# A change to a kernel

A Trainium2 kernel in Tile for eight cores. Each change is traced through the code before it is run; then its result is given, and at the end why.

## The inputs

From the reference program:

~~~python
kernel_name = 'mk_seq_preln_d1_jaxref_r4_21166e'
_drawn_inputs = setup_float32
def setup_float32(seed: int=0):
    np.random.seed(seed)
    _w = jnp.asarray
    def _L0_attn_setup():
        import jax, jax.numpy as jnp
        import numpy as np
        N_EMBED = 512
        N_HEAD = 16
        HEAD_DIM = N_EMBED // N_HEAD
        BATCH, SEQ = (2, 512)
        def _rotate_half(t):
            d = t.shape[-1] // 2
            x1, x2 = (t[..., :d], t[..., d:])
            return jnp.concatenate([-x2, x1], axis=-1)
        key = jax.random.key(0)
        k1, k2, k3 = jax.random.split(key, 3)
        x = jax.random.normal(k1, (BATCH, SEQ, N_EMBED), dtype=jnp.float32)
        w_attn = jax.random.normal(k2, (N_EMBED, (N_HEAD + 2) * HEAD_DIM), dtype=jnp.float32) * N_EMBED ** (-0.5)
        w_out = jax.random.normal(k3, (N_EMBED, N_EMBED), dtype=jnp.float32) * N_EMBED ** (-0.5)
        return {'x': x, 'w_attn': w_attn, 'w_out': w_out}
    _L0_attn_in = _L0_attn_setup()
    def _L0_ffn_setup():
        import jax, jax.numpy as jnp
        import numpy as np
        SEQ, BS, D, F, E = (256, 2, 512, 512, 8)
        key = jax.random.key(0)
        ks = jax.random.split(key, 8)
        s = 0.02
        return {'hidden_states': jax.random.normal(ks[0], (SEQ, BS, D), jnp.float32), 'router_w': jax.random.normal(ks[1], (D, E), jnp.float32) * s, 'gate_w': jax.random.normal(ks[2], (E, D, F), jnp.float32) * s, 'up_w': jax.random.normal(ks[3], (E, D, F), jnp.float32) * s, 'down_w': jax.random.normal(ks[4], (E, F, D), jnp.float32) * s, 'shared_gate_w': jax.random.normal(ks[5], (D, F), jnp.float32) * s, 'shared_up_w': jax.random.normal(ks[6], (D, F), jnp.float32) * s, 'shared_down_w': jax.random.normal(ks[7], (F, D), jnp.float32) * s}
    _L0_ffn_in = _L0_ffn_setup()
    _d = {'L0_attn_x': _L0_attn_in['x'], 'L0_attn_w_attn': _L0_attn_in['w_attn'], 'L0_attn_w_out': _L0_attn_in['w_out'], 'L0_ffn_router_w': _L0_ffn_in['router_w'], 'L0_ffn_gate_w': _L0_ffn_in['gate_w'], 'L0_ffn_up_w': _L0_ffn_in['up_w'], 'L0_ffn_down_w': _L0_ffn_in['down_w'], 'L0_ffn_shared_gate_w': _L0_ffn_in['shared_gate_w'], 'L0_ffn_shared_up_w': _L0_ffn_in['shared_up_w'], 'L0_ffn_shared_down_w': _L0_ffn_in['shared_down_w']}
    _x0 = _d['L0_attn_x']
    _d['L0_attn_x'] = jax.random.normal(jax.random.fold_in(jax.random.key(0), 1), (8, 512, 512), dtype=_x0.dtype)
    del _x0
    return _d
def setup_float32(seed=0):
    import zlib
    import numpy as np
    out = dict(_drawn_inputs(seed))
    spreads = {}
    factors = {'L0_ffn_router_w': 2.862,
     'L0_ffn_gate_w': 2.704,
     'L0_ffn_up_w': 2.676,
     'L0_ffn_down_w': 2.676}
    for name, (base, spread) in spreads.items():
        noise = np.random.default_rng([zlib.crc32(name.encode()), seed]).standard_normal(out[name].shape)
        drawn = base * np.exp(spread * noise) if base else spread * noise
        out[name] = jnp.asarray(drawn.astype(out[name].dtype))
    for name, factor in factors.items():
        out[name] = (out[name] * factor).astype(out[name].dtype)
    return out
def setup_inputs():
    return {k: jnp.asarray(v).astype(jnp.bfloat16) for k, v in setup_float32(0).items()}
~~~

## The kernel

This version passes the check below. Parts that the changes do not touch are left out, as marked.

~~~python
import contextlib
import ml_dtypes
import numpy as np
import concourse.bass as bass
import concourse.tile as tile
from concourse import mybir
from concourse.libnrt import PhysicalAddress, get_dma_mask_from_physical, logical_to_physical_core_id
BF = mybir.dt.bfloat16
F32 = mybir.dt.float32
I32 = mybir.dt.int32
I16 = mybir.dt.int16
ACT = mybir.ActivationFunctionType
ALU = mybir.AluOpType
AX = mybir.AxisListType
# ... lines 15 to 23 left out
EPS = 1e-5
# ... lines 25 to 28 left out
def _consts():
# ... lines 30 to 36 left out
    ident = np.eye(128)
    tri = np.triu(np.ones((128, 128)), 1)
    ones = np.ones((128, 128))
# ... lines 40 to 48 left out
    w8 = np.tile(np.tile(8.0 - np.arange(8), 4)[None, :], (128, 1))
# ... lines 50 to 59 left out
    def tile(self, shape, dtype, name, bufs=None):
        i = self.turn[name] = self.turn.get(name, -1) + 1
        b = self.banks[self.names[name][i % len(self.names[name])]]
        if dtype != F32:
            b = b.bitcast(dtype)
        n = int(np.prod(shape[1:]))
        b = b[:, 0:n]
        if len(shape) == 3:
            b = b.rearrange("p (a n) -> p a n", a=shape[1])
        if len(shape) == 4:
            b = b.rearrange("p (a b n) -> p a b n", a=shape[1], b=shape[2])
        return b
def kernel(tc, ins, outs):
# ... lines 73 to 80 left out
    with tc.tile_pool(name="const", bufs=1) as cp, tc.tile_pool(name="wts", bufs=1) as wp, tc.tile_pool(name="keep", bufs=1) as kp, contextlib.ExitStack() as outer:
        hx = cp.tile([128, 8, 512], BF, name="hx")
        x_sb, hs = hx[:, 0:4, :], hx[:, 4:8, :]
        mt = cp.tile([128, matsc.shape[1]], BF, name="mt")
        fc32 = cp.tile([128, f32c.shape[1]], F32, name="fc32")
        sl16 = cp.tile([128, NSLOT], I16, name="sl16")
        wo = wp.tile([128, 4, 512], BF, name="wo")
        wr = wp.tile([128, 4, 8], BF, name="wr")
        wsg, wsu, wsd = (wp.tile([128, 4, 512], BF, name=n) for n in ("wsg", "wsu", "wsd"))
        weg, weu, wed = ([wp.tile([128, 4, 512], BF, name=f"{n}{e}") for e in range(m)] for n, m in (("weg", NE), ("weu", NE), ("wed", EARLY)))
        ident, tri, ones = (mt[:, 128 * i : 128 * (i + 1)] for i in range(3))
# ... lines 92 to 95 left out
        w8 = fc32[:, 128:160].rearrange("p (t e) -> p t e", e=8)
        partid = fc32[:, 160:168]
        mA, mB = fc32[:, 168:169], fc32[:, 169:170]
        eps4, mhalf4 = fc32[:, 170:174], fc32[:, 174:178]
        base = fc32[:, 178:210].rearrange("p (t e) -> p t e", e=8)
        ones8 = fc32[:, 210:218]
        x1 = cp.tile([128, 4, 512], F32, name="x1")
        n2 = cp.tile([128, 2, 4, 512], BF, name="n2")
        n2T = cp.tile([128, 2, 4, 512], BF, name="n2T")
        ob, xs = n2[:, 0, :, :], n2[:, 1, :, :]
        y = n2T[:, 0, :, :]
        qa = kp.tile([128, 9, 512], BF, name="qa")
        qk, attnT = qa[:, 0:5, :], qa[:, 5:9, :]
        S, yT = qa[:, 0:4, :], qa[:].rearrange("p a n -> p (a n)")[:, 2048:4608].rearrange("p (a n) -> p a n", a=4)
        vt = kp.tile([128, 4, 33], BF, name="vt")
        rstd = kp.tile([128, 4], F32, name="rstd")
        rrow = kp.tile([128, 512], F32, name="rrow")
        slotrow = rrow[:].bitcast(I16)[:, 0:512]
        flag = kp.tile([1, 1], F32, name="flag")
        bad = kp.tile([1, 1], I32, name="bad")
# ... lines 116 to 121 stand in the diff
        ohw = kp.tile([128, 4, 8], BF, name="ohw")
        oh = kp.tile([128, 4, 8], BF, name="oh")
# ... lines 124 to 134 stand in the diff
            rs = sp.tile([128, 1], F32, name="rs")
            nc.vector.bn_stats(out=st[:], in_=pw)
            nc.vector.bn_aggr(out=mv[:], in_=st[:])
            nc.vector.tensor_scalar(out=rs[:], in0=mv[:, 1:2], scalar1=EPS, scalar2=None, op0=ALU.add)
            nc.gpsimd.tensor_tensor(out=rs[:], in0=rs[:], in1=mhalf4[:, 0:1], op=ALU.pow)
            return mv, rs
        def ln2_shift(mv, rs, sp):
            nm = sp.tile([128, 1], F32, name="nm")
            nc.gpsimd.tensor_scalar(out=nm[:], in0=mv[:, 0:1], scalar1=rs[:], scalar2=-1.0, op0=ALU.mult, op1=ALU.mult)
            return nm
        def ln2_norm(src, mv, rs, n2f):
            nc.vector.tensor_scalar(out=n2f, in0=src, scalar1=mv[:, 0:1], scalar2=rs[:], op0=ALU.subtract, op1=ALU.mult)
            return n2f
        def ln2(tb, pw, sp):
            mv, rs = ln2_stats(pw, sp)
            nc.vector.tensor_copy(out=x1[:, tb, :], in_=pw)
            n2f = ln2_norm(x1[:, tb, :], mv, rs, G[:, 2, :].bitcast(F32))
            nc.gpsimd.tensor_copy(out=n2[:, 0, tb, :], in_=n2f)
            nc.gpsimd.tensor_tensor(out=n2[:, 1, tb, :], in0=n2f, in1=n2[:, 0, tb, :], op=ALU.subtract)
        def transp(tb, hl, pt, act):
            for dc in range(4):
                nc.tensor.transpose(pt[:, dc, :], n2[:, hl, tb, dc * 128 : (dc + 1) * 128], ident)
            if act:
                nc.scalar.copy(out=n2T[:, hl, :, tb * 128 : tb * 128 + 128], in_=pt[:])
            else:
                nc.vector.tensor_copy(out=n2T[:, hl, :, tb * 128 : tb * 128 + 128], in_=pt[:])
        def shared_gu_mm(qh, fc, p, parts=(0, 1)):
            hsl = slice(qh * 256, qh * 256 + 256)
            for i in parts:
                w = (wsg, wsu)[i]
                for dc in range(4):
                    nc.tensor.matmul(p[:, i, :], lhsT=w[:, dc, fc * 128 : (fc + 1) * 128], rhs=n2T[:, 0, dc, hsl], start=dc == 0, stop=dc == 3)
        def shared_gu_silu(p, sp, g=None):
            g = g if g is not None else sp.tile([128, 256], F32, name="g")
            nc.scalar.activation(out=g[:], in_=p[:, 0, :], func=ACT.Silu)
            return g
        def shared_gu_act(qh, fc, p, sp, g=None):
            g = g if g is not None else shared_gu_silu(p, sp)
            nc.vector.tensor_tensor(out=hs[:, fc, qh * 256 : qh * 256 + 256], in0=g[:], in1=p[:, 1, :], op=ALU.mult)
        def shared_down(tb, dsl, pd):
            for fc in range(4):
                nc.tensor.matmul(pd, lhsT=hs[:, fc, tb * 128 : tb * 128 + 128], rhs=wsd[:, fc, dsl], start=fc == 0, stop=False)
# ... lines 177 to 197 stand in the diff
        def ranks(ppos, base):
            for tb in range(4):
                if base:
                    nc.tensor.matmul(ppos[:, tb, :], lhsT=ones, rhs=base128, start=True, stop=False)
                for t2 in range(tb):
                    nc.tensor.matmul(ppos[:, tb, :], lhsT=ones, rhs=oh[:, t2, :], start=t2 == 0 and not base, stop=False)
                nc.tensor.matmul(ppos[:, tb, :], lhsT=tri, rhs=oh[:, tb, :], start=tb == 0 and not base, stop=True)
        def slots_fast(ppos, sp):
            t1 = sp.tile([128, 4, 8], F32, name="rt1", bufs=1)
            nc.vector.tensor_tensor(out=t1[:], in0=ppos[:], in1=oh[:], op=ALU.mult)
            nc.vector.reduce_sum(out=slot[:], in_=t1[:], axis=AX.X)
        def slots_of(r, sp):
            t1 = sp.tile([128, 4, 8], F32, name="rt1", bufs=1)
            t2 = sp.tile([128, 4], F32, name="rt2", bufs=1)
            nc.vector.tensor_scalar(out=t1[:], in0=r[:], scalar1=0.0, scalar2=None, op0=ALU.is_ge)
            nc.vector.tensor_tensor(out=ohw[:], in0=t1[:], in1=oh[:], op=ALU.mult)
            nc.vector.tensor_scalar(out=t1[:], in0=r[:], scalar1=float(CAP), scalar2=None, op0=ALU.is_lt)
            nc.vector.tensor_tensor(out=ohw[:], in0=t1[:], in1=ohw[:], op=ALU.mult)
            nc.vector.tensor_tensor(out=t1[:], in0=base, in1=r[:], op=ALU.add)
            nc.vector.tensor_tensor(out=t1[:], in0=t1[:], in1=ohw[:], op=ALU.mult)
            nc.vector.reduce_sum(out=slot[:], in_=t1[:], axis=AX.X)
            nc.vector.reduce_sum(out=t2[:], in_=ohw[:], axis=AX.X)
            nc.vector.tensor_scalar(out=t2[:], in0=t2[:], scalar1=-BIG, scalar2=BIG, op0=ALU.mult, op1=ALU.add)
            nc.vector.tensor_tensor(out=slot[:], in0=slot[:], in1=t2[:], op=ALU.add)
        def firsts(pc):
            nc.vector.tensor_tensor_scan(out=first[:, 1:9], data0=ones8, data1=pc, initial=0.0, op0=ALU.mult, op1=ALU.add)
            nc.vector.tensor_scalar(out=nums[:, 8:16], in0=first[0:1, 0:8], scalar1=512.0, scalar2=None, op0=ALU.min)
        def dense_slots(oh, sp):
            t1 = sp.tile([128, 4, 8], F32, name="rt3", bufs=1)
            t2 = sp.tile([128, 8], F32, name="rt4", bufs=1)
            t3 = sp.tile([128, 4], F32, name="rt5", bufs=1)
            nc.vector.tensor_tensor(out=t2[:], in0=first[:, 0:8], in1=base[:, 0, :], op=ALU.subtract)
            nc.vector.tensor_tensor(out=t1[:], in0=t2[:].unsqueeze(1).broadcast_to([128, 4, 8]), in1=oh[:], op=ALU.mult)
            nc.vector.reduce_sum(out=t3[:], in_=t1[:], axis=AX.X)
            nc.vector.tensor_tensor(out=t3[:], in0=t3[:], in1=slot[:], op=ALU.add)
# ... lines 233 to 243 stand in the diff
        def shaped(ap, e, dyn):
            return ap.shape_from_register(nc.tensor.shape_register(e)) if dyn else ap
        def gather(bank, halves=(0, 1), dyn=False):
            for half in halves:
                for dc in range(4):
                    pg = bank(half * 4 + dc)
                    for e in range(half * 4, half * 4 + 4):
                        for tb in range(4):
                            nc.tensor.matmul(shaped(pg[:, e % 4 * CAP : e % 4 * CAP + CAP], e, dyn), lhsT=xs[:, tb, dc * 128 : (dc + 1) * 128], rhs=shaped(G[:, tb, e * CAP : e * CAP + CAP], e, dyn), start=tb == 0, stop=tb == 3)
                    nc.scalar.copy(out=xg[:, dc, half * 512 : half * 512 + 512], in_=pg)
        def slot_rows(prow):
            for tb in range(4):
                for i in range(2):
                    nc.tensor.matmul(prow[:, tb, :], lhsT=dense[:, i, tb : tb + 1].broadcast_to([128, 128]), rhs=ident, start=i == 0, stop=i == 1)
            nc.scalar.copy(out=slotrow, in_=prow.rearrange("p a b -> p (a b)"))
        def build_s():
            for k in range(4):
                nc.vector.tensor_scalar(out=S[:, k, :], in0=slotrow, scalar1=partid[:, k : k + 1], scalar2=None, op0=ALU.is_equal)
        def trouble(pc, sp):
            om = sp.tile([1, 1], F32, name="om", bufs=1)
            nc.vector.reduce_max(out=om[:], in_=pc[0:1, :], axis=AX.X)
            nc.vector.scalar_tensor_tensor(out=om[:], in0=om[:], scalar=float(CAP), in1=flag[:], op0=ALU.is_gt, op1=ALU.add)
            nc.vector.scalar_tensor_tensor(out=om[:], in0=first[0:1, 8:9], scalar=512.0, in1=om[:], op0=ALU.is_gt, op1=ALU.add)
# ... lines 267 to 269 left out
        def load_rest():
            nc.sync.dma_start(out=wo[:], in_=ins["L0_attn_w_out"][:, :].rearrange("(c p) n -> p c n", p=128))
            for t, k in ((wsg, "gate"), (wsu, "up"), (wsd, "down")):
                nc.sync.dma_start(out=t[:], in_=ins[f"L0_ffn_shared_{k}_w"][:, :].rearrange("(c p) n -> p c n", p=128))
            nc.sync.dma_start(out=wr[:], in_=ins["L0_ffn_router_w"][:, :].rearrange("(c p) n -> p c n", p=128))
# ... lines 275 to 280 left out
        with contextlib.ExitStack() as stack:
            sp = outer.enter_context(tc.tile_pool(name="fr", bufs=2))
            stack.enter_context(tc.manual_schedule())
            attn = stack.enter_context(contextlib.ExitStack())
            ap = attn.enter_context(tc.tile_pool(name="att", bufs=1))
            pp = outer.enter_context(tc.tile_pool(name="attp", bufs=1, space=PSUM))
            ring = stack.enter_context(contextlib.ExitStack())
            pr = ring.enter_context(tc.tile_pool(name="ringp", bufs=3, space=PSUM))
            def ps_tile():
                return pr.tile([128, 2, 512], F32, name="ps")
            wa = ap.tile([128, 4, 576], BF, name="wa")
# ... lines 292 to 308 left out
            for _ in range(7):
                pw = ps_tile()
# ... lines 311 to 322 left out
            for tb in range(4):
# ... lines 324 to 327 left out
                st = sp.tile([128, 6], F32, name="st")
# ... lines 329 to 344 left out
            for j, sl in ((1, slice(512, 576)), (0, slice(0, 512))):
                pc = ps_tile()[:, 0, 0 : sl.stop - sl.start]
# ... lines 347 to 356 left out
            pmm = pp.tile([128, 512], F32, name="pzo")
# ... lines 358 to 367 left out
                p = pp.tile([128, 512], F32, name="pm")
# ... lines 369 to 383 left out
            prs = pp.tile([128, 512], F32, name="pzo")
# ... lines 385 to 410 left out
            pv = pp.tile([128, 4, 32], F32, name="pzo")
# ... lines 412 to 417 left out
            def scores(u):
                qh, c, kp = u
# ... lines 420 to 426 left out
                for hp in range(2):
                    nc.scalar.activation(out=pT[:, 2 * hp : 2 * hp + 2, :, :].rearrange("p a b q -> p (a b q)"), in_=pss[hp][:].rearrange("p a q -> p (a q)"), func=ACT.Exp, scale=SCALE)
            def pv(qh, c):
                p = pp.tile([128, 512], F32, name="pzo")
# ... lines 431 to 436 left out
                rz = ap.tile([128, 2, 4], F32, name="rz", bufs=2)
                nc.vector.reciprocal(out=rz[:], in_=o[:, :, :, 32])
                an = ap.tile([128, 2, 128], BF, name="an", bufs=2)
                nc.vector.tensor_tensor(out=an[:].rearrange("p t (h d) -> p t h d", h=4), in0=o[:, :, :, 0:32], in1=rz[:].unsqueeze(3).broadcast_to([128, 2, 4, 32]), op=ALU.mult)
                held["an"] = p, an
            def pv_tr(qh, c, ts, act=False):
                p, an = held["an"]
                tt = p[:].bitcast(BF)[:, 640:896].rearrange("p (t n) -> p t n", t=2)
                for t in ts:
                    nc.tensor.transpose(tt[:, t, :], an[:, t, :], ident)
                o = qh * 256 + ts[0] * 128
                (nc.scalar.copy if act else nc.vector.tensor_copy)(out=attnT[:, c, o : o + 128 * len(ts)], in_=tt[:, ts[0] : ts[-1] + 1, :])
            fill, held = {}, {}
            def at(i, f):
                fill.setdefault(i, []).append(f)
            def rope(c, qh):
                rope_el(c, qh, rope_mm(c, qh))
            def check_sq(c):
                sq = held[c] = ap.tile([128, 512], BF, name=f"sq{c}")
                src = qk[:, c, :]
                nc.gpsimd.tensor_tensor(out=sq[:], in0=src, in1=src, op=ALU.mult)
            def check_max(pn):
                for c in range(5):
                    nc.tensor.matmul(pn[0:32, :], lhsT=sel[:, c, :], rhs=held[c][:], start=c == 0, stop=c == 4)
                mx = held["mx"] = sp.tile([32, 1], F32, name="mx", bufs=1)
                nc.vector.reduce_max(out=mx[:], in_=pn[0:32, :], axis=AX.X)
            def check_flag_mm(pf):
                nc.tensor.matmul(pf[0:1, 0:32], lhsT=held["mx"][:], rhs=ident32[0:32, 0:32], start=True, stop=True)
            def check_flag(pf):
                mr = sp.tile([1, 2], F32, name="mr", bufs=1)
                nc.vector.reduce_max(out=mr[:, 0:1], in_=pf[0:1, 0:16], axis=AX.X)
                nc.vector.tensor_tensor(out=mr[:, 1:2], in0=pf[0:1, 16:17], in1=mr[:, 0:1], op=ALU.mult)
                nc.vector.tensor_scalar(out=flag[:], in0=mr[:, 1:2], scalar1=(SAFE / SCALE) ** 2, scalar2=None, op0=ALU.is_gt)
            def post_out(tb):
                pw = pp.tile([128, 512], F32, name="pm")
                outproj(tb, pw[:])
                held["ln", tb] = ln2_stats(pw[:], sp)
                nc.vector.tensor_copy(out=x1[:, tb, :], in_=pw[:])
            def post_norm(tb):
# ... lines 476 to 487 stand in the diff
                shared_gu_act(qh, fc, p, sp)
            for i, c, qh in ((0, 1, 0), (1, 2, 0), (3, 3, 0), (4, 0, 1), (5, 1, 1), (7, 2, 1), (8, 3, 1)):
                at(i, lambda c=c, qh=qh: rope(c, qh))
            at(0, lambda: tables(1))
            for i, c in ((2, 4), (6, 0), (7, 1), (9, 2), (9, 3)):
                at(i, lambda c=c: check_sq(c))
            at(10, lambda: post_out(0))
            at(11, lambda: post_out(1))
            at(12, lambda: post_norm(0))
# ... lines 497 to 503 stand in the diff
                if i > 8:
                    if i % 2:
                        pv_tr(*units[i - 2][0:2], (0, 1))
                    else:
                        pv(*units[i - 1][0:2])
                for f in fill.get(i, ()):
                    f()
                if 0 < i <= 8 and i % 2 == 0:
                    pv(*units[i - 1][0:2])
                if 1 < i <= 8 and i % 2:
                    pv_tr(*units[i - 2][0:2], (0, 1))
            wus = ap.tile([128, 1], BF, name="wus")
            nc.scalar.activation(out=wus[:], in_=wue[:], func=ACT.Silu)
            pv(1, 3)
# ... lines 518 to 530 stand in the diff
            rw = mp.tile([128, 7, 2], BF, name="rw")
# ... lines 532 to 596 stand in the diff
                    pgu = []
                    for w, n in ((weg, "pg"), (weu, "pu")):
                        p = pp.tile([128, 4, CAP], F32, name=n, bufs=2)
                        for fc in range(4):
                            for dc in range(4):
                                nc.tensor.matmul(shaped(p[:, fc, :], e, dyn), lhsT=w[e][:, dc, fc * 128 : (fc + 1) * 128], rhs=shaped(xg[:, dc, e * CAP : e * CAP + CAP], e, dyn), start=dc == 0, stop=dc == 3)
                        pgu.append(p)
                    g = n2T[:, 1, e % 2, :].rearrange("p (a n) -> p a n", a=4)
                    nc.scalar.activation(out=g, in_=pgu[0][:], func=ACT.Silu)
                    nc.vector.tensor_tensor(out=he[:, e, :, :], in0=g, in1=pgu[1][:], op=ALU.mult)
            def down(dh, pp, start, dyn):
                for e in range(NE):
                    py = [pp.tile([128, CAP], F32, name=f"py{i}") for i in range(2)]
                    for i in range(2):
                        d = (2 * dh + i) * 128
                        for fc in range(4):
                            nc.tensor.matmul(shaped(py[i], e, dyn), lhsT=wed[e][:, fc, d : d + 128], rhs=shaped(he[:, e, fc, :], e, dyn), start=fc == 0, stop=fc == 3)
                    nc.scalar.copy(out=yT[:, 2 * dh, bass.ds(start[0][e], CAP)], in_=py[0])
                    nc.vector.tensor_copy(out=yT[:, 2 * dh + 1, bass.ds(start[1][e], CAP)], in_=py[1])
            def turn(dh, pp):
                for h in range(2):
                    pt = pp.tile([128, 2, 2, 128], BF, name="pt")
                    for k in range(2):
                        for i in range(2):
                            nc.tensor.transpose(pt[:, k, i, :], yT[:, 2 * dh + i, (2 * h + k) * 128 : (2 * h + k + 1) * 128], ident)
                    (nc.scalar.copy if h else nc.vector.tensor_copy)(out=y[:, 2 * h : 2 * h + 2, dh * 256 : dh * 256 + 256], in_=pt[:].rearrange("p k i n -> p k (i n)"))
            def combine_a(dh, tb, pp):
                pa = pp.tile([128, 256], F32, name="pa", bufs=2)
                shared_down(tb, slice(dh * 256, dh * 256 + 256), pa[:])
                return pa
            def combine_b(dh, tb, dst, pp, pa=None):
                dsl = slice(dh * 256, dh * 256 + 256)
                tsl = slice(tb * 128, (tb + 1) * 128)
                new = pa is None
                if new:
                    pa = pp.tile([128, 256], F32, name="pa", bufs=2)
                for k in range(4):
                    nc.tensor.matmul(pa[:], lhsT=S[:, k, tsl], rhs=y[:, k, dsl], start=new and k == 0, stop=k == 3)
                nc.vector.tensor_tensor(out=dst[:, tb, dsl], in0=pa[:], in1=x1[:, tb, dsl], op=ALU.add)
            groups = [list(range(8))]
            chunks = [(dh, tb) for dh in range(2) for tb in range(4)]
            def arm_root(arm):
                lo = arm.logical - arm.logical % 8
                return [PhysicalAddress.from_phys(logical_to_physical_core_id(lo + r, arm.node_id_4), node_id=arm.node_id_4) for r in range(8)]
# ... lines 641 to 659 left out
            def experts(dyn):
                start = load_nums(8, ENG.Activation), load_nums(8, ENG.DVE)
                gate_up(pp, dyn)
                if not dyn:
                    slot_rows(pp.tile([128, 4, 128], F32, name="pa", bufs=2)[:])
                build_s()
                for dh in range(2):
# ... lines 667 to 669 left out
                    for tb in range(4):
                        pa = pas[tb] if tb < 2 else combine_a(dh, tb, pp)
                        combine_b(dh, tb, ob, pp, pa)
                        dsl = slice(dh * 256, dh * 256 + 256)
                        nc.scalar.dma_start(out=out[0, tb * 128 : (tb + 1) * 128, dsl], in_=ob[:, tb, dsl])
            bv = nc.values_load(bad[0:1, 0:1], min_val=0, max_val=1)
            with tc.collective(replica_groups=groups, shared_outs=[rv[:], rw[:]], sems=len(chunks) + 1) as cc:
                with tc.If(bv > 0, preferred_fallthrough_block=False) as cmp:
                    with tc.tile_pool(name="slows", bufs=1) as sp:
                        for c in range(4):
                            for h in range(4):
                                r = slice(h * 32, h * 32 + 32)
                                for qb in range(4):
                                    qsl = slice(qb * 128, qb * 128 + 128)
                                    p1 = pp.tile([128, 512], F32, name="pm")
                                    nc.tensor.matmul(p1[:], lhsT=qk[r, c, qsl], rhs=qk[r, 4, :], start=True, stop=True, tile_position=(h * 32, 0))
                                    m = sp.tile([128, 1], F32, name="m")
                                    nc.vector.reduce_max(out=m[:], in_=p1[:], axis=AX.X)
                                    nm = sp.tile([128, 1], F32, name="nm")
                                    nc.vector.tensor_scalar(out=nm[:], in0=m[:], scalar1=-SCALE, scalar2=None, op0=ALU.mult)
                                    pe = G[:, 0, :].bitcast(F32)
                                    z = sp.tile([128, 1], F32, name="z")
                                    nc.scalar.activation(out=pe[:], in_=p1[:], func=ACT.Exp, scale=SCALE, bias=nm[:], accum_out=z[:])
                                    rzz = sp.tile([128, 1], F32, name="rzz")
                                    nc.vector.reciprocal(out=rzz[:], in_=z[:])
                                    pb = G[:, 1, 0:512]
                                    nc.vector.tensor_scalar(out=pb[:], in0=pe[:], scalar1=rzz[:], scalar2=None, op0=ALU.mult)
                                    pt = pp.tile([128, 4, 128], BF, name="ptt")
                                    for kb in range(4):
                                        nc.tensor.transpose(pt[:, kb, :], pb[:, kb * 128 : (kb + 1) * 128], ident)
                                    ptS = G[:, 1, 512:1024].rearrange("p (a n) -> p a n", a=4)
                                    nc.vector.tensor_copy(out=ptS[:], in_=pt[:])
                                    po = pp.tile([128, 128], F32, name="po")
                                    for kb in range(4):
                                        nc.tensor.matmul(po[r, :], lhsT=vt[:, kb, 0:32], rhs=ptS[:, kb, :], start=kb == 0, stop=kb == 3, tile_position=(0, h * 32))
                                    nc.vector.tensor_copy(out=attnT[r, c, qsl], in_=po[r, :])
                        for tb in range(4):
                            pw = pp.tile([128, 512], F32, name="pm")
                            outproj(tb, pw[:])
                            ln2(tb, pw[:], sp)
                            for hl in range(2):
                                transp(tb, hl, pp.tile([128, 4, 128], BF, name="pm"), False)
                        for qh in range(2):
                            for fc in range(4):
                                p = pp.tile([128, 2, 256], F32, name="pm")
                                shared_gu_mm(qh, fc, p)
                                shared_gu_act(qh, fc, p, sp, shared_gu_silu(p, sp, G[:, 3, 0:512].bitcast(F32)))
# ... lines 717 to 723 stand in the diff
                        make_xs()
                    def route_round(sp, pp):
                        slots_of(rk, sp)
                        build_g()
                        pc = pp.tile([128, 8], F32, name="pc")
                        counts(pc[:], ohw)
                        firsts(pc[:])
                        dense_slots(ohw, sp)
                        gather(lambda k: pp.tile([128, 512], F32, name="pa", bufs=2)[:])
                    with tc.For_i(0, ROUNDS - 1, 1):
                        nc.vector.tensor_scalar(out=rk[:], in0=rk[:], scalar1=-float(CAP), scalar2=None, op0=ALU.add)
                        with tc.tile_pool(name="ovs", bufs=1) as sp:
                            route_round(sp, pp)
                            slot_rows(pp.tile([128, 4, 128], F32, name="pa")[:])
                            build_s()
                            start = load_nums(8, ENG.Activation), load_nums(8, ENG.DVE)
                            gate_up(pp, False)
                            for dh in range(2):
                                down(dh, pp, start, False)
                                turn(dh, pp)
                                for tb in range(4):
                                    combine_b(dh, tb, x1, pp)
                    with tc.tile_pool(name="rss", bufs=1) as sp:
                        nc.vector.tensor_scalar(out=rk[:], in0=rk[:], scalar1=float(CAP * (ROUNDS - 1)), scalar2=None, op0=ALU.add)
# ... lines 748 to 753 left out
~~~

## The check

Each version is built for the chip and then run in the instruction-level simulator with its race detector on. The run must end, and the outputs must be finite and agree with the reference within bounds. A version can fail by a data race, a semaphore race, a deadlock, NaN or inf, wrong values, a read of memory that it has not written, or a refusal by the build. The simulator fills memory that was never written with NaN and refuses most reads of bytes that still belong to an earlier tile. Tile gives a tile its slot at its first write; tiles of one tag take their slots in the order in which the code first writes them, while other ready work may be reordered; a deadlock over slots is found when the kernel is built. The race detector takes semaphore waits and drains, with what follows from them, as order. Queue order serves between TensorE's matmuls and transposes, except in the row-tile case below; on another engine it does not order a compute instruction's write after an earlier compute instruction's read, whatever the distance. It also counts as data races, when nothing orders them, two engines on one PSUM bank and 32-partition quadrant, reads included; two matmuls from different row tiles of one tiling mode into one bank and quadrant; and two Pool instructions in which different Q7 cores both read or both write the same 16 partitions, the cores being counted from each operand's start partition. A wait on an engine's compute instruction covers its earlier compute instructions. Most reads of SBUF or PSUM bytes last written under another tensor's name are refused, padding included.

## Change 1, to the kernel above

~~~diff
--- before.py
+++ after.py
@@ -116,6 +116,9 @@
         sc = kp.tile([128, 4], F32, name="sc")
         slot = kp.tile([128, 4], F32, name="slot")
         rk = kp.tile([128, 4, 8], F32, name="rk")
+        wrc = kp.tile([128, 2, 4, 8], BF, name="wrc")
+        mv23 = kp.tile([128, 2, 2], F32, name="mv23")
+        rs23, nm23, a23, b23, u23 = (kp.tile([128, 2], F32, name=n) for n in ("rs23", "nm23", "a23", "b23", "u23"))
         first = kp.tile([128, 9], F32, name="first")
         nums = kp.tile([1, 16], I32, name="nums")
         dense = kp.tile([128, 2, 4], BF, name="dense")
@@ -124,11 +127,14 @@
         G = kp.tile([128, 4, NSLOT], BF, name="G")
         he = G[:].rearrange("p a n -> p (a n)").rearrange("p (e f s) -> p e f s", e=NE, f=4)
         xg = kp.tile([128, 4, NSLOT], BF, name="xg")
-        def outproj(tb, pw):
+        def outproj(tb, pw, parts=(0, 1)):
             tsl = slice(tb * 128, tb * 128 + 128)
-            for c in range(4):
-                nc.tensor.matmul(pw, lhsT=attnT[:, c, tsl], rhs=wo[:, c, :], start=c == 0, stop=False)
-            nc.tensor.matmul(pw, lhsT=ident, rhs=x_sb[:, tb, :], start=False, stop=True)
+            if 0 in parts:
+                nc.tensor.matmul(pw, lhsT=ident, rhs=x_sb[:, tb, :], start=True, stop=False)
+                for c in range(3):
+                    nc.tensor.matmul(pw, lhsT=attnT[:, c, tsl], rhs=wo[:, c, :], start=False, stop=False)
+            if 1 in parts:
+                nc.tensor.matmul(pw, lhsT=attnT[:, 3, tsl], rhs=wo[:, 3, :], start=False, stop=True)
         def ln2_stats(pw, sp):
             st = sp.tile([128, 6], F32, name="st")
             mv = sp.tile([128, 2], F32, name="mv")
@@ -177,21 +183,27 @@
         def logits(pl, tb):
             for i in range(8):
                 nc.tensor.matmul(pl[:, tb, :], lhsT=n2T[:, i // 4, i % 4, tb * 128 : (tb + 1) * 128], rhs=wr[:, i % 4, :], start=i == 0, stop=i == 7)
-        def route_a(pl, sp, ties):
+        def route_fast(pl, tbs, sp, rs=None):
+            mxl = sp.tile([128, 2], F32, name="mxl", bufs=2)
+            nc.vector.reduce_max(out=mxl[:], in_=pl[:, tbs, :], axis=AX.X)
+            nc.vector.tensor_tensor(out=oh[:, tbs, :], in0=pl[:, tbs, :], in1=mxl[:].unsqueeze(2).broadcast_to([128, 2, 8]), op=ALU.is_equal)
+            if rs is not None:
+                nc.vector.tensor_tensor(out=mxl[:], in0=mxl[:], in1=rs, op=ALU.mult)
+            nc.scalar.activation(out=sc[:, tbs], in_=mxl[:], func=ACT.Tanh, scale=0.5)
+        def sigm(tbs):
+            nc.vector.tensor_scalar(out=sc[:, tbs], in0=sc[:, tbs], scalar1=0.5, scalar2=0.5, op0=ALU.mult, op1=ALU.add)
+        def route_slow(pl, sp):
             mxl = sp.tile([128, 4], F32, name="mxl", bufs=1)
             nc.vector.reduce_max(out=mxl[:], in_=pl[:], axis=AX.X)
             nc.scalar.activation(out=sc[:], in_=mxl[:], func=ACT.Tanh, scale=0.5)
             mxb = mxl[:].unsqueeze(2).broadcast_to([128, 4, 8])
-            if ties:
-                eq = sp.tile([128, 4, 8], F32, name="eq", bufs=1)
-                nc.vector.tensor_tensor(out=eq[:], in0=pl[:], in1=mxb, op=ALU.is_equal)
-                nc.vector.tensor_tensor(out=eq[:], in0=eq[:], in1=w8, op=ALU.mult)
-                em = sp.tile([128, 4], F32, name="em", bufs=1)
-                nc.vector.reduce_max(out=em[:], in_=eq[:], axis=AX.X)
-                nc.vector.tensor_tensor(out=oh[:], in0=em[:].unsqueeze(2).broadcast_to([128, 4, 8]), in1=w8, op=ALU.is_equal)
-            else:
-                nc.vector.tensor_tensor(out=oh[:], in0=pl[:], in1=mxb, op=ALU.is_equal)
-            nc.vector.tensor_scalar(out=sc[:], in0=sc[:], scalar1=0.5, scalar2=0.5, op0=ALU.mult, op1=ALU.add)
+            eq = sp.tile([128, 4, 8], F32, name="eq", bufs=1)
+            nc.vector.tensor_tensor(out=eq[:], in0=pl[:], in1=mxb, op=ALU.is_equal)
+            nc.vector.tensor_tensor(out=eq[:], in0=eq[:], in1=w8, op=ALU.mult)
+            em = sp.tile([128, 4], F32, name="em", bufs=1)
+            nc.vector.reduce_max(out=em[:], in_=eq[:], axis=AX.X)
+            nc.vector.tensor_tensor(out=oh[:], in0=em[:].unsqueeze(2).broadcast_to([128, 4, 8]), in1=w8, op=ALU.is_equal)
+            sigm(slice(0, 4))
         def counts(pc, oh):
             for tb in range(4):
                 nc.tensor.matmul(pc, lhsT=ones, rhs=oh[:, tb, :], start=tb == 0, stop=tb == 3)
@@ -233,11 +245,10 @@
             nc.vector.tensor_copy(out=dense[:, 0, :], in_=t3[:])
             nc.vector.tensor_tensor(out=dense[:, 1, :], in0=t3[:], in1=dense[:, 0, :], op=ALU.subtract)
         def make_xs():
-            nc.gpsimd.tensor_scalar(out=xs[:, 3, :], in0=n2[:, 0, 3, :], scalar1=sc[:, 3:4], scalar2=None, op0=ALU.mult)
-            for tb in range(3):
+            for tb in range(4):
                 nc.scalar.activation(out=xs[:, tb, :], in_=n2[:, 0, tb, :], func=ACT.Copy, scale=sc[:, tb : tb + 1])
-        def build_g():
-            for h in range(2):
+        def build_g(halves=(0, 1)):
+            for h in halves:
                 hsl = slice(h * NSLOT // 2, (h + 1) * NSLOT // 2)
                 for tb in range(4):
                     nc.vector.tensor_scalar(out=G[:, tb, hsl], in0=sl16[:, hsl], scalar1=slot[:, tb : tb + 1], scalar2=None, op0=ALU.is_equal)
@@ -476,12 +487,21 @@
                 n2f = ln2_norm(x1[:, tb, :], *held["ln", tb], ap.tile([128, 512], F32, name="t1", bufs=2)[:])
                 nc.gpsimd.tensor_copy(out=n2[:, 0, tb, :], in_=n2f)
                 nc.gpsimd.tensor_tensor(out=n2[:, 1, tb, :], in0=n2f, in1=n2[:, 0, tb, :], op=ALU.subtract)
-            def post_tr(tb):
-                p = pp.tile([128, 512], F32, name="pm")[:].bitcast(BF).rearrange("p (a c n) -> p a c n", a=2, c=4)
+            def center():
+                p = pp.tile([128, 512], F32, name="pm")
+                for dc in range(4):
+                    nc.tensor.matmul(p[:, 0:8], lhsT=ones, rhs=wr[:, dc, :], start=dc == 0, stop=dc == 3)
+                wc = ap.tile([128, 4, 8], F32, name="wc")
+                nc.vector.scalar_tensor_tensor(out=wc[:], in0=p[:, 0:8].unsqueeze(1).broadcast_to([128, 4, 8]), scalar=-1.0 / 512, in1=wr[:], op0=ALU.mult, op1=ALU.add)
+                nc.gpsimd.tensor_copy(out=wrc[:, 0, :, :], in_=wc[:])
+                nc.gpsimd.tensor_tensor(out=wrc[:, 1, :, :], in0=wc[:], in1=wrc[:, 0, :, :], op=ALU.subtract)
+            def post_tr(tb, p=None):
+                act = p is not None
+                p = (p if act else pp.tile([128, 512], F32, name="pm")[:]).bitcast(BF).rearrange("p (a c n) -> p a c n", a=2, c=4)
                 for hl in range(2):
                     for dc in range(4):
                         nc.tensor.transpose(p[:, hl, dc, :], n2[:, hl, tb, dc * 128 : (dc + 1) * 128], ident)
-                nc.vector.tensor_copy(out=n2T[:, :, :, tb * 128 : tb * 128 + 128], in_=p)
+                (nc.scalar.copy if act else nc.vector.tensor_copy)(out=n2T[:, :, :, tb * 128 : tb * 128 + 128], in_=p)
             def shared_gu(qh, fc):
                 p = pp.tile([128, 2, 256], F32, name="pm")
                 shared_gu_mm(qh, fc, p)
@@ -497,7 +517,9 @@
             at(13, lambda: check_max(pp.tile([128, 512], F32, name="pm")[:]))
             at(13, lambda: post_norm(1))
             at(14, lambda: post_tr(0))
-            at(15, lambda: post_tr(1))
+            at(9, center)
+            at(15, lambda: held.update(o2=pp.tile([128, 512], F32, name="pm")))
+            at(15, lambda: outproj(2, held["o2"][:], (0,)))
             units = [(qh, c, kp) for qh in range(2) for c in range(4) for kp in range(2)]
             for i, u in enumerate(units):
                 scores(u)
@@ -518,13 +540,14 @@
             ring.close()
             pq = outer.enter_context(tc.tile_pool(name="postp", bufs=1, space=PSUM))
             bank = [pq.tile([128, 512], F32, name=f"b{i}")[:] for i in range(6)]
-            bank += [pp.tile([128, 512], F32, name=n)[:] for n in ("pm", "pzo")]
+            pair = [b.rearrange("p (a n) -> p a n", a=2) for b in bank]
+            post_tr(1, bank[3])
+            outproj(3, bank[5], (0,))
+            pv_tr(1, 3, (0,))
+            pv_tr(1, 3, (1,))
+            bank += [held["o2"][:], pp.tile([128, 512], F32, name="pzo")[:]]
             pair = [b.rearrange("p (a n) -> p a n", a=2) for b in bank]
             half = [b.bitcast(BF)[:, 0:512].rearrange("p (c n) -> p c n", c=4) for b in bank]
-            small = [b[:, 0:32].rearrange("p (t e) -> p t e", e=8) for b in bank]
-            shared_gu_mm(0, 0, pair[0])
-            pv_tr(1, 3, (0,), True)
-            pv_tr(1, 3, (1,))
             attn.close()
             mp = outer.enter_context(tc.tile_pool(name="moe", bufs=1))
             rv = mp.tile([128, 7, 4, 512], BF, name="rv")
@@ -532,65 +555,92 @@
             for e in range(EARLY, NE):
                 wed.append(mp.tile([128, 4, 512], BF, name=f"wed{e}"))
                 nc.sync.dma_start(out=wed[e][:], in_=ins["L0_ffn_down_w"][e, :, :].rearrange("(c p) n -> p c n", p=128))
-            shared_gu_act(0, 0, pair[0], sp)
-            outproj(2, bank[4])
-            s2 = ln2_stats(bank[4], sp)
-            nc.scalar.copy(out=x1[:, 2, :], in_=bank[4])
-            d2 = ln2_shift(*s2, sp)
-            outproj(3, bank[5])
-            s3 = ln2_stats(bank[5], sp)
-            nc.scalar.copy(out=x1[:, 3, :], in_=bank[5])
-            d3 = ln2_shift(*s3, sp)
-            shared_gu_mm(0, 1, pair[1])
-            shared_gu_mm(0, 2, pair[2])
-            pl = small[6]
+            pl = bank[4][:, 0:32].rearrange("p (t e) -> p t e", e=8)
+            ppos, pc, pf = bank[4][:, 32:64].rearrange("p (t e) -> p t e", e=8), bank[4][:, 64:72], bank[4][:, 128:256]
+            o = {2: bank[6], 3: bank[5]}
+            raw = G[:, 2:4, :].rearrange("p a (t n) -> p a t n", t=2)
+            rawT = xg[:, 0:2, :].rearrange("p a (c n) -> p a c n", c=4)
+            def stats(tb):
+                st = sp.tile([128, 6], F32, name="st")
+                nc.vector.bn_stats(out=st[:], in_=o[tb])
+                nc.vector.bn_aggr(out=mv23[:, tb - 2, :], in_=st[:])
+                r = rs23[:, tb - 2 : tb - 1]
+                nc.vector.tensor_scalar(out=r, in0=mv23[:, tb - 2, 1:2], scalar1=EPS, scalar2=None, op0=ALU.add)
+                nc.gpsimd.tensor_tensor(out=r, in0=r, in1=mhalf4[:, 0:1], op=ALU.pow)
+            def hi(tb):
+                nc.scalar.copy(out=raw[:, 0, tb - 2, :], in_=o[tb])
+            def lo(tb):
+                nc.vector.tensor_tensor(out=raw[:, 1, tb - 2, :], in0=o[tb], in1=raw[:, 0, tb - 2, :], op=ALU.subtract)
+            def raw_tr(tb, hl, p):
+                for dc in range(4):
+                    nc.tensor.transpose(p[:, dc, :], raw[:, hl, tb - 2, dc * 128 : (dc + 1) * 128], ident)
+                nc.scalar.copy(out=rawT[:, hl, :, (tb - 2) * 128 : (tb - 1) * 128], in_=p)
+            def raw_logits(tb):
+                terms = [(a, b, dc) for a, b in ((0, 0), (1, 0), (0, 1)) for dc in range(4)]
+                for i, (a, b, dc) in enumerate(terms):
+                    nc.tensor.matmul(pl[:, tb, :], lhsT=rawT[:, a, dc, (tb - 2) * 128 : (tb - 1) * 128], rhs=wrc[:, b, dc, :], start=i == 0, stop=i == len(terms) - 1)
+            outproj(2, o[2], (1,))
+            outproj(3, o[3], (1,))
+            hi(2)
+            stats(3)
+            hi(3)
+            lo(2)
             logits(pl, 0)
             logits(pl, 1)
-            f2 = ln2_norm(x1[:, 2, :], *s2, G[:, 0, :].bitcast(F32))
-            nc.scalar.activation(out=n2[:, 0, 2, :], in_=x1[:, 2, :], func=ACT.Identity, scale=s2[1][:], bias=d2[:])
-            nc.gpsimd.tensor_tensor(out=n2[:, 1, 2, :], in0=f2, in1=n2[:, 0, 2, :], op=ALU.subtract)
-            f3 = ln2_norm(x1[:, 3, :], *s3, G[:, 1, :].bitcast(F32))
-            nc.scalar.activation(out=n2[:, 0, 3, :], in_=x1[:, 3, :], func=ACT.Identity, scale=s3[1][:], bias=d3[:])
-            nc.vector.tensor_tensor(out=n2[:, 1, 3, :], in0=f3, in1=n2[:, 0, 3, :], op=ALU.subtract)
-            transp(2, 0, half[0], True)
-            shared_gu_mm(0, 3, pair[3], (0,))
-            transp(3, 0, half[7], True)
-            shared_gu_mm(0, 3, pair[3], (1,))
-            transp(2, 1, half[0], True)
-            transp(3, 1, half[7], False)
-            ths = [shared_gu_silu(pair[fc], sp) for fc in (1, 2)]
-            logits(pl, 2)
-            logits(pl, 3)
-            route_a(pl, sp, False)
-            make_xs()
-            ppos, pc = small[6], bank[6][:, 64:72]
+            shared_gu_mm(0, 0, pair[0], (0,))
+            raw_tr(2, 0, half[7])
+            stats(2)
+            shared_gu_mm(0, 0, pair[0], (1,))
+            lo(3)
+            raw_tr(3, 0, half[2])
+            route_fast(pl, slice(0, 2), sp)
+            shared_gu_mm(0, 1, pair[1], (0,))
+            sigm(slice(0, 2))
+            raw_tr(2, 1, half[7])
+            shared_gu_mm(0, 1, pair[1], (1,))
+            raw_tr(3, 1, half[2])
+            for tb in (2, 3):
+                nc.scalar.copy(out=x1[:, tb, :], in_=o[tb])
+            for tb in (0, 1):
+                nc.gpsimd.tensor_scalar(out=xs[:, tb, :], in0=n2[:, 0, tb, :], scalar1=sc[:, tb : tb + 1], scalar2=None, op0=ALU.mult)
+            shared_gu_mm(0, 2, pair[3], (0,))
+            raw_logits(2)
+            raw_logits(3)
+            route_fast(pl, slice(2, 4), sp, rs23[:])
+            shared_gu_mm(0, 2, pair[3], (1,))
             counts(pc, oh)
             ranks(ppos, True)
-            check_flag_mm(bank[6][:, 128:256])
+            check_flag_mm(pf)
+            sigm(slice(2, 4))
+            nc.vector.tensor_tensor(out=a23[:], in0=rs23[:], in1=sc[:, 2:4], op=ALU.mult)
+            nc.vector.scalar_tensor_tensor(out=b23[:], in0=mv23[:, :, 0], scalar=-1.0, in1=a23[:], op0=ALU.mult, op1=ALU.mult)
+            nc.scalar.activation(out=xs[:, 2, :], in_=x1[:, 2, :], func=ACT.Identity, scale=a23[:, 0:1], bias=b23[:, 0:1])
             nc.vector.tensor_scalar(out=nums[:, 0:8], in0=pc[0:1, :], scalar1=1.0, scalar2=float(CAP), op0=ALU.max, op1=ALU.min)
             slots_fast(ppos, sp)
-            build_g()
-            for fc in (1, 2):
-                shared_gu_act(0, fc, pair[fc], sp, ths[fc - 1])
-            shared_gu_mm(1, 0, pair[0])
-            shared_gu_mm(1, 1, pair[7])
+            build_g((0,))
+            nc.vector.tensor_scalar(out=xs[:, 3, :], in0=x1[:, 3, :], scalar1=a23[:, 1:2], scalar2=b23[:, 1:2], op0=ALU.mult, op1=ALU.add)
+            build_g((1,))
+            nc.vector.scalar_tensor_tensor(out=nm23[:], in0=mv23[:, :, 0], scalar=-1.0, in1=rs23[:], op0=ALU.mult, op1=ALU.mult)
+            for tb in (2, 3):
+                nc.scalar.activation(out=n2[:, 0, tb, :], in_=x1[:, tb, :], func=ACT.Identity, scale=rs23[:, tb - 2 : tb - 1], bias=nm23[:, tb - 2 : tb - 1])
+            shared_gu_mm(0, 3, pair[7])
             num = load_nums(0, ENG.PE)
             for e in (0, 4):
                 nc.tensor.move_shape([nc.tensor.shape_register(e + i) for i in range(4)], [[(1, num[e + i])] for i in range(4)])
-            gather(lambda k: bank[4 + k % 2], (0,), True)
+            gather(lambda k: bank[5 + k % 2], (0,), True)
             firsts(pc)
-            check_flag(bank[6][:, 128:256])
+            check_flag(pf)
             trouble(pc, sp)
-            gather(lambda k: bank[4 + k % 2], (1,), True)
+            gather(lambda k: bank[5 + k % 2], (1,), True)
             dense_slots(oh, sp)
-            shared_gu_act(0, 3, pair[3], sp)
-            shared_gu_act(1, 0, pair[0], sp)
-            shared_gu_act(1, 1, pair[7], sp)
-            shared_gu_mm(1, 2, pair[1])
-            shared_gu_mm(1, 3, pair[2])
-            for fc in (2, 3):
-                shared_gu_act(1, fc, pair[fc - 1], sp)
-            slot_rows(bank[7].rearrange("p (a b) -> p a b", a=4))
+            for fc, b in zip(range(4), (0, 1, 3, 7)):
+                shared_gu_act(0, fc, pair[b], sp)
+            transp(2, 0, half[3], False)
+            transp(3, 0, half[6], False)
+            for fc, b in zip(range(4), (0, 1, 2, 7)):
+                shared_gu_mm(1, fc, pair[b])
+                shared_gu_act(1, fc, pair[b], sp)
+            slot_rows(bank[4].rearrange("p (a b) -> p a b", a=4))
         if True:
             def gate_up(pp, dyn):
                 for e in range(NE):
@@ -717,7 +767,7 @@
                         pl = pp.tile([128, 4, 8], F32, name="ptt")
                         for tb in range(4):
                             logits(pl, tb)
-                        route_a(pl, sp, True)
+                        route_slow(pl, sp)
                         ppos = pp.tile([128, 4, 8], F32, name="ptt")
                         ranks(ppos, False)
                         nc.vector.tensor_copy(out=rk[:], in_=ppos[:])
~~~

### Trace

1. The diff, in order.
 - `kp` gains `wrc`, `mv23`, `rs23, nm23, a23, b23, u23`.
 - `outproj` starts with the identity matmul and can be split after `attnT` c=2.
 - `route_a` becomes `route_fast`, `sigm`, `route_slow`. Tags: `mxl`, `eq`, `em`.
 - `make_xs` runs on ScalarE only; `build_g` takes halves.
 - `center` writes `wrc` through `pm` and `wc`; `post_tr` may take a bank.
 - Slot 9 gains `center`. Slot 15 drops `post_tr(1)` and opens `o2` on `pm`.
 - The tail is rebuilt: `bank[6]` is `o2`, `bank[7]` is a later `pzo`, small results move to `bank[4]`, `raw` lies in `G[:, 2:4]`, `rawT` in `xg[:, 0:2]`.
 - The slow path calls `route_slow`.

2. Does the split `outproj` for block 2 read `attnT` early? Units run i = qh*8 + c*2 + kp. At i=14 `pv(*units[13][0:2])` is pv(1,2); at i=15 `pv_tr(*units[13][0:2], (0, 1))` comes before the fill loop and writes `attnT[:, 2, 256:512]`. Part 0 reads c=0..2 only. Part 1 reads c=3 after `pv_tr(1, 3, (0,))` and `(1,)`. The order of reads is right.

3. Can the open accumulation in `o2` lose its bits? Part 0 uses start=True and part 1 start=False, so nothing may start in that bank between. Printed users of `pm` are slots 9 (`center`), 10, 11, 13 and 14, all before slot 15; after `o2` no `pm` tile is created in the printed tail. `pv(1, 3)` uses `pzo`, and scores use the ring. `bank[5]` likewise sees only `outproj(3, ..., (0,))` and then part 1. The sums survive.

4. Slots. `pm` and `pzo` have one buffer each. `o2` follows the `pm` of `post_tr(0)`, whose last reader is its copy. The `pzo` of `bank[7]` is first written by `raw_tr(2, 0, half[7])`, after both `pv_tr` calls have used the older one. `pq` takes six banks after `ring.close()`, where the ring had 3 × 2. No later tile is needed to free an earlier one, so no cycle appears.

5. `center`. `ones` times `wr[:, dc, :]` over dc=0..3 puts the 512-row column sum of each expert on every partition. Then `scalar=-1.0 / 512` and `in1=wr[:]` give wr minus its mean, shape [128,4,8]. One input is in PSUM, one in SBUF, which VectorE may take. GpSimd then reads only SBUF `wc` and `wrc`. Both operands start at partition 0, so cores keep to their own 16 partitions.

6. Are raw logits equivalent? (o − mean)·wr·rs = rs·(o·wrc). The argmax needs no rs, since rs > 0; `route_fast(..., rs23[:])` multiplies `mxl` by rs after the equality test and before Tanh. `raw` hi plus lo times `wrc` hi plus lo omits only lo·lo, about 2^-18 relative. Each `pl[:, tb, :]` group has 12 matmuls, start at 0, stop at 11. Finite and close values follow.

7. Views: with `NSLOT` 1024 (from `half * 512` and `G[:, 3, 0:512].bitcast(F32)` use), `raw` is [128,2,2,512] and `rawT` [128,2,4,256]. `raw_tr` writes columns 0:128 and 128:256 for every c, for both hl, before `raw_logits`. `build_g((0,))` overwrites G[:, 2:4] and `gather` overwrites `xg` afterwards; Tile tracks these reads under the same tile names.

8. Bank 4 carries pl 0:32, ppos 32:64, pc 64:72, pf 128:256. A start matmul clears the bank's bits, not its data, as the Trainium skill's PSUM page says, so completed groups keep their values. The groups are issued one after another: pl 0, 1, 2, 3, pc, four ppos, pf. None is left open across another's start. VectorE and ScalarE reads in the same bank, and reads of `o[2]` by both engines, are under Tile's bank tracking, which serializes engine pairs.

9. Does `slot_rows(bank[4])` destroy something wanted? `slots_fast`, `firsts(pc)`, `check_flag(pf)` and `trouble(pc, sp)` all precede it. `dense` is written by `dense_slots` before it. That closes.

10. Gather copies all 512 columns of `pg` while dynamic shapes may write fewer. Banks 5 and 6 were filled across 512 fp32 columns by `outproj(3)` and `outproj(2)`, under the same tiles. No unwritten column is read. At the end every bank has been written in full: 0, 1, 2, 7 by pairs; 3 by `pair[3]` with transposes above; 4 by `slot_rows`; 5, 6 by outproj. The later mapping of names to banks is left out, but stale columns are finite; bf16 pairs read as fp32 take the exponent of a finite bf16.

11. xs. Blocks 0 and 1 are written by GpSimd after `sigm(slice(0, 2))`; their old lo halves were transposed in `post_tr`. Block 2 is ScalarE Identity with a=rs·sc, b=−mean·a; block 3 is VectorE with two fp32 pointer scalars, the same dtype as the VectorE page asks. All four exist before `gather`. `build_g((1,))` comes before the second half of gather.

12. n2T. Lo columns 256:512 are no longer written. `logits` runs for blocks 0 and 1 only; `shared_gu_mm` reads index 0; `g = n2T[:, 1, e % 2, :]` writes before it is read. Index 0 columns 256:512 come from `transp(2, ...)` and `transp(3, ...)` after `n2[:, 0, 2:4]` is normalized with `nm23`. The half-1 matmuls come after them. No stale read.

13. `pair[3]` for fc 2 and `pair[7]` for fc 3 are read by `shared_gu_act(0, fc, ...)` with banks (0, 1, 3, 7), matching the matmuls. `half[3]` and `half[6]` are reused after those reads and after gather. `post_tr(1, bank[3])` splits into 2×4×128 bf16, one whole bank, and its ScalarE copy precedes `pair[3]` use.

14. Slow path: `outproj` with both parts is the same sum; `route_slow` writes mxl, eq, em, oh, sc before use; `make_xs` follows. `attn.close()` comes after the last use of `an`, `t1`, `wc`.

15. Space. New persistent bytes are 128 for `wrc`, 16 for `mv23`, 5×8 for the rest, under 400 with padding; `wc` adds 128 in the attention pool. The visible large tiles already reach about 197 KiB per partition, but the `mt` width and other left-out tiles prevent a total. This is a real but unproved build risk.

16. No certain fault was found. The riskiest new access is the full-bank copy in `gather` from banks 5 and 6, closed by `outproj` having filled both; the other is the open `o2` group, closed by the absence of a later `pm` write. The forecast is a pass, with the unseen space total as the main remaining doubt.

Verdict before the run: it passes the check (chance of passing: 80 in 100).

### Result

The version passed the check.

## Why change 1 passed

A near version read memory that it had not written, or went out of bounds:

~~~text
concourse.bass_interp.WorkerFailure: Worker process crashed during simulation: 1 (exit code 1), 2 (exit code 1), 3 (exit code 1), 4 (exit code 1), 5 (exit code 1), 6 (exit code 1), 7 (exit code 1), 8 (exit code 1)
Worker 1 raised RuntimeError: Attempt to read data for psum tensor b4_1070 (id: 76) accessed memory that's potentially conflicting with
- ps_944 (line 301, id: 65)
(The other workers' errors are in this exception's `raised`, and on stderr.)
~~~

From that version to this one:

~~~diff
--- before.py
+++ after.py
@@ -636,10 +636,10 @@
             for fc, b in zip(range(4), (0, 1, 3, 7)):
                 shared_gu_act(0, fc, pair[b], sp)
-            transp(2, 0, half[2], False)
-            transp(3, 0, half[2], False)
-            for fc, b in zip(range(4), (0, 1, 3, 7)):
+            transp(2, 0, half[3], False)
+            transp(3, 0, half[6], False)
+            for fc, b in zip(range(4), (0, 1, 2, 7)):
                 shared_gu_mm(1, fc, pair[b])
                 shared_gu_act(1, fc, pair[b], sp)
-            slot_rows(bank[2].rearrange("p (a b) -> p a b", a=4))
+            slot_rows(bank[4].rearrange("p (a b) -> p a b", a=4))
         if True:
             def gate_up(pp, dyn):
~~~

The easiest place to break was the coverage of bank 4. In the tail `pl`, `ppos`, `pc` and `pf` use only its columns 0:32, 32:64, 64:72 and 128:256, and `check_flag_mm` writes just row 0, 32 columns, of the last. The rest still holds bytes from the closed ring's `ps`.

Expert tiles such as `pg` are read whole (`in_=pgu[0][:]`), while with `dyn` the matmuls write only the `shaped` columns. The `tile` helper maps such names onto `self.banks`. So a bank reused there must have been filled under its own name.

The near version ran `slot_rows` on `bank[2]`, leaving bank 4 partly written, and the simulator refused a read of `b4_1070` over `ps_944`. That the reader was an expert evacuation is likely; the message does not name the instruction, and the name-to-bank table is left out.

Here `slot_rows(bank[4]...)` writes 4 × 128 = 512 columns on 128 partitions, after the last use of `pc` and `pf`. Bank 2 loses `slot_rows` but is filled by `shared_gu_mm(1, 2, pair[2])`, 2 × 256 columns. The rule, that most reads of bytes last written under another tensor's name are refused, comes from the check and the message.

On a chip. No chip run of this version is shown, and a pass in the simulator leaves that open.

The trace in hindsight. The forecast was right. Step 10 decided it: it lists every bank as filled, "4 by `slot_rows`", which the near version shows to be essential. It rests on the left-out name-to-bank mapping.

Step 3: the list of printed `pm` users is incomplete; it omits the `p = pp.tile([128, 512], F32, name="pm")` printed just before `prs`, whose surrounding lines are left out, and the one in `shared_gu`, for which no call is printed.

Step 6: "Each `pl[:, tb, :]` group has 12 matmuls" holds for blocks 2 and 3 only; `logits` gives blocks 0 and 1 eight each.

Step 7: "`build_g((0,))` overwrites G[:, 2:4]" is false; it writes columns 0:512 of 1024, and `build_g((1,))` the rest.

Step 12: "Lo columns 256:512 are no longer written" and "`logits` runs for blocks 0 and 1 only" hold for the fast tail alone; `g` also writes there, and the slow arm runs `transp` for both `hl` and `logits` for four blocks.

Step 16 ranked banks 5 and 6 first; the near version failed on bank 4. The space doubt of step 15 is settled by the build.

To carry over. When small results or scratch move between PSUM banks that later expert tiles reuse, check that each bank has been written in full under its new name before a full-width read that follows dynamically shaped matmuls.
